# A change to a kernel

A Trainium2 kernel in raw Bass. Each change is traced through the code before it is run; then its result is given, and at the end why.

## The inputs

From the reference program:

~~~python
kernel_name = 'mk_macaron_d1_jaxref_r8_b58ce0'
_drawn_inputs = setup_inputs
def setup_inputs(seed: int=0):
    np.random.seed(seed)
    _w = jnp.asarray
    def _L0_attn_setup():
        import jax, jax.numpy as jnp
        import numpy as np
        D_MODEL, N_HEADS, N_KV, HEAD_DIM, D_LAT = (128, 8, 2, 128, 32)
        N_REP = N_HEADS // N_KV
        B, T = (2, 256)
        key = jax.random.key(seed)
        ks = jax.random.split(key, 8)
        s = lambda fan_in: 1.0 / np.sqrt(fan_in)
        return {'x': jax.random.normal(ks[0], (B, T, D_MODEL), jnp.float32), 'wq': jax.random.normal(ks[1], (D_MODEL, N_HEADS * HEAD_DIM), jnp.float32) * s(D_MODEL), 'wk_down': jax.random.normal(ks[2], (D_MODEL, N_KV * D_LAT), jnp.float32) * s(D_MODEL), 'wv_down': jax.random.normal(ks[3], (D_MODEL, N_KV * D_LAT), jnp.float32) * s(D_MODEL), 'wk_up': jax.random.normal(ks[4], (D_LAT, HEAD_DIM), jnp.float32) * s(D_LAT), 'wv_up': jax.random.normal(ks[5], (D_LAT, HEAD_DIM), jnp.float32) * s(D_LAT), 'wo': jax.random.normal(ks[6], (N_HEADS * HEAD_DIM, D_MODEL), jnp.float32) * s(N_HEADS * HEAD_DIM)}
    _L0_attn_in = _L0_attn_setup()
    def _L0_ffn_setup():
        import jax, jax.numpy as jnp
        import numpy as np
        TOP_K = 2
        EPS = 1e-10
        key = jax.random.key(seed)
        k1, k2, k3, k4 = jax.random.split(key, 4)
        B, S, H, E = (4, 256, 128, 8)
        tokens = jax.random.normal(k1, (B, S, H), dtype=jnp.float32)
        router_w = jax.random.normal(k2, (E, H), dtype=jnp.float32) * (1.0 / np.sqrt(H))
        router_b = jax.random.normal(k3, (E,), dtype=jnp.float32) * 0.01
        expert_weights = jax.random.normal(k4, (E, H, H), dtype=jnp.float32) * (1.0 / np.sqrt(H))
        return {'tokens': tokens, 'router_w': router_w, 'router_b': router_b, 'expert_weights': expert_weights}
    _L0_ffn_in = _L0_ffn_setup()
    _d = {'L0_attn_x': _L0_attn_in['x'], 'L0_attn_wq': _L0_attn_in['wq'], 'L0_attn_wk_down': _L0_attn_in['wk_down'], 'L0_attn_wv_down': _L0_attn_in['wv_down'], 'L0_attn_wk_up': _L0_attn_in['wk_up'], 'L0_attn_wv_up': _L0_attn_in['wv_up'], 'L0_attn_wo': _L0_attn_in['wo'], 'L0_ffn_router_w': _L0_ffn_in['router_w'], 'L0_ffn_router_b': _L0_ffn_in['router_b'], 'L0_ffn_expert_weights': _L0_ffn_in['expert_weights']}
    _x0 = _d['L0_attn_x']
    _d['L0_attn_x'] = jax.random.normal(jax.random.fold_in(jax.random.key(seed), 1), (4, 1024, 128), dtype=_x0.dtype)
    del _x0
    return _d
def setup_inputs(seed=0):
    import zlib
    import numpy as np
    out = dict(_drawn_inputs(seed))
    spreads = {}
    factors = {}
    for name, (base, spread) in spreads.items():
        noise = np.random.default_rng([zlib.crc32(name.encode()), seed]).standard_normal(out[name].shape)
        drawn = base * np.exp(spread * noise) if base else spread * noise
        out[name] = jnp.asarray(drawn.astype(out[name].dtype))
    for name, factor in factors.items():
        out[name] = (out[name] * factor).astype(out[name].dtype)
    return out
~~~

## The kernel

This version passes the check below. Parts that the changes do not touch are left out, as marked.

~~~python
from contextlib import ExitStack
import concourse.bass as bass
from concourse import mybir
F32 = mybir.dt.float32
F32R = mybir.dt.float32r
BF16 = mybir.dt.bfloat16
FP16 = mybir.dt.float16
ALU = mybir.AluOpType
ACT = mybir.ActivationFunctionType
AX = mybir.AxisListType
NB, T, D = 4, 1024, 128
P = 128
NT = T // P
CH = 512
NC = T // CH
TC = CH // P
NE = 8
NH, NKV, DL = 8, 2, 32
NR = NH // NKV
NU = NH * NC
SCALE = float(D) ** -0.5
LN_EPS = 1e-5
EPS = 1e-10
# ... lines 24 to 61 stand in the diff
    h, c = divmod(u, NC)
    return h * NBL + (TC - 1 if c == 0 else NBL - 1)
UNIT_ENDS = {last_block(u): u for u in range(NU)}
# ... lines 65 to 72 stand in the diff
def job_slot(j):
    return j * 3 // 2
JOB_AT = {job_slot(j): j for j in range(JOBS)}
ENTRIES = []
for _m in range(NS):
    if _m % NBL == MAX_LEAD - NBL - ROW_LEAD:
        ENTRIES.append(("row", _m // NBL - 1))
# ... lines 80 to 87 stand in the diff
    return not isinstance(b, int) or 0 <= b < NB
def need(engine, semaphore, value):
    if not isinstance(value, int) or value > 0:
        engine.wait_ge(semaphore, value)
# ... lines 92 to 112 left out
def macaron(nc, x, wq, wk_down, wv_down, wk_up, wv_up, wo, router_w, router_b, experts, out):
    ctx = ExitStack()
    with ctx:
        def sb(name, shape, dt=F32):
            return ctx.enter_context(nc.sbuf_tensor(name, shape, dt))
        def sem(name):
            return ctx.enter_context(nc.semaphore(name))
        def sems(name, n):
            return [sem(f"{name}{i}") for i in range(n)]
        bank = [ctx.enter_context(nc.psum_tensor(f"bank{i}", [P, CH], F32)) for i in range(8)]
# ... lines 123 to 127 left out
        half_power = sb("half_power", [P, NT])
# ... lines 129 to 140 left out
        down_hi = sb("down_hi", [P, 2 * NKV * DL], F32R)
        down_lo = sb("down_lo", [P, 2 * NKV * DL], F32R)
        we_hi = sb("we_hi", [P, NE * D], F32R)
        we_lo = sb("we_lo", [P, NE * D], F32R)
        rw_hi = sb("rw_hi", [P, NE], F32R)
        rw_lo = sb("rw_lo", [P, NE], F32R)
        wo_lat = sb("wo_lat", [P, NKV, D])
        x0 = sb("x0", [P, NT, D])
        x1 = sb("x1", [P, NT, D])
# ... lines 150 to 164 stand in the diff
        g_k = sb("g_k", [P, NT, NE])
# ... lines 166 to 173 stand in the diff
        k_lo = sb("k_lo", [NKV * DL, T], F32R)
# ... lines 175 to 191 stand in the diff
        const_step = sem("const_step")
        set_up = sem("set_up")
        prep_pe = sem("prep_pe")
# ... lines 195 to 197 left out
        bn_done = sems("bn_done", 3)
        stat_step = sems("stat_step", 3)
        rstd_step = sems("rstd_step", 3)
        xn_ready = sems("xn_ready", 3)
        xT_psum = sems("xT_psum", 3)
        xhi_ready = sems("xhi_ready", 3)
        xlo_ready = sems("xlo_ready", 3)
        logits_done = sems("logits_done", 2)
# ... lines 206 to 212 stand in the diff
        k_done = sem("k_done")
        v_done = sem("v_done")
        qhi_ready = sem("qhi_ready")
        qlo_ready = sem("qlo_ready")
# ... lines 217 to 223 stand in the diff
        m_merged = sem("m_merged")
        mT_psum = sem("mT_psum")
        mT_ready = sem("mT_ready")
        mlo_ready = sem("mlo_ready")
# ... lines 228 to 234 stand in the diff
        yT_ready = sem("yT_ready")
        attn_done = sem("attn_done")
        x2_ready = sem("x2_ready")
# ... lines 238 to 247 stand in the diff
            sp.dma_start(wk_up_sb[:], wk_up).then_inc(w_loaded, N_DMA)
            sp.dma_start(wv_up_sb[:], wv_up).then_inc(w_loaded, N_DMA)
            sp.dma_start(rw_sb[:], router_w).then_inc(w_loaded, N_DMA)
# ... lines 251 to 272 left out
            def slot(k, s):
# ... lines 274 to 281 left out
                if real(b):
                    if ls == STACK_1:
# ... lines 284 to 304 stand in the diff
        @block.gpsimd
        def _(pool):
            steps = [0]
            def step(ins):
                ins.then_inc(const_step, 1)
                steps[0] += 1
                pool.wait_ge(const_step, steps[0])
# ... lines 312 to 322 left out
            select(mask_kq[:], 0, [[1, P]], -1, ALU.is_ge, MASKED)
# ... lines 324 to 332 stand in the diff
                    h = ls // NBL
# ... lines 334 to 355 stand in the diff
            def copy(dst, src):
                return nc.scalar.activation(dst, src, ACT.Copy)
            act.wait_ge(w_loaded, 9 * N_DMA)
# ... lines 359 to 363 left out
            for n in range(2):
                act.wait_ge(prep_pe, 2 + n)
                copy(wqT[:, cols(n)], bank[1 + n][:]).then_inc(prep_act, 1)
            act.wait_ge(prep_pe, 4)
# ... lines 368 to 398 stand in the diff
            def slot(k, s):
                b, ls = at(k, s + ROW_LEAD)
# ... lines 401 to 407 left out
                if real(b):
# ... lines 409 to 411 left out
                    nc.scalar.activation(prob[:, ls % NP, 0:w], bank[ST + ls % NST][:, 0:w], ACT.Exp,
                                         scale=SCALE).then_inc(p_ready, 1)
            def front(b, s):
# ... lines 415 to 420 stand in the diff
                        need(act, stacked[h], b * N_DMA * (6 if h % NR == 0 else 3))
                    for c in range(NC):
                        act.wait_ge(k_done, b * NC + c + 1)
                        copy(k_hi[:, cols(c)], bank[FB + c][0:NKV * DL, :]).then_inc(khi_ready, 1)
                if 1 <= s - PROJ <= NKV * NC:
                    n = s - PROJ - 1
                    g, c = divmod(n, NC)
                    act.wait_ge(q_done, b * NKV * NC + n + 1)
# ... lines 429 to 435 stand in the diff
                if 0 <= n < NKV * NC:
                    g, c = divmod(n, NC)
                    act.wait_ge(yT_psum, b * NKV * NC + n + 1)
                    copy(yT[:, g, cols(c)], bank[FB + n % NFB][:]).then_inc(yT_ready, 1)
            def back(b, s):
# ... lines 441 to 446 stand in the diff
            V = nc.vector
# ... lines 448 to 457 stand in the diff
            dve.wait_ge(prep_act, 1)
            low(we_lo[:], we_sb[:], we_hi[:]).then_inc(prep_dve, 1)
            dve.wait_ge(prep_act, 2)
            low(down_lo[:], down_sb[:], down_hi[:]).then_inc(prep_dve, 1)
            dve.wait_ge(prep_act, 4)
            low(rw_lo[:], bank[0][:, 2 * DL:2 * DL + NE], rw_hi[:]).then_inc(prep_dve, 1)
# ... lines 464 to 475 stand in the diff
                        if n == 0:
                            dve.wait_ge(bn_done[l], (b + 1) * NT)
# ... lines 478 to 495 stand in the diff
                if n == 2:
# ... lines 497 to 504 stand in the diff
            logits = bank[FB][:, 0:NT * NE].rearrange("p (t e) -> p t e", t=NT)
            def routing(b, f, lo, hi):
                def step(n, op, *args, **kw):
                    if lo <= n < hi:
                        if n == 0:
                            dve.wait_ge(logits_done[f], b + 1)
                        else:
                            dve.wait_ge(gate_step[f], b * GATE_STEPS + n)
                        if n == 13:
                            dve.wait_ge(gate_exp[f], b + 1)
                        op(*args, **kw).then_inc(gate_step[f], 1)
# ... lines 516 to 537 left out
                step(19, V.tensor_scalar, r[6], r[5], EPS, 2.0, ALU.max, ALU.mult)
                step(20, V.reciprocal, r[6], r[6])
# ... lines 540 to 595 stand in the diff
                    u = UNIT_ENDS[ls]
# ... lines 597 to 609 stand in the diff
                if real(b) and ls % NBL == NBL - 1:
                    h = ls // NBL
                    dve.wait_ge(mx_red, b * NS + ls + 1)
# ... lines 613 to 615 left out
                if real(b):
                    h, (i, kc) = ls // NBL, MBLOCKS[ls % NBL]
                    w = min(CH, (i + 1) * P - kc * CH)
# ... lines 619 to 632 stand in the diff
            def front(b, s):
                if s == FRONT:
                    dve.wait_ge(x_loaded, (b + 1) * N_DMA)
# ... lines 636 to 642 stand in the diff
                        dve.wait_ge(khi_ready, b * NC + c + 1)
                        low(k_lo[:, cols(c)], bank[FB + c][0:NKV * DL, :], k_hi[:, cols(c)]).then_inc(klo_ready, 1)
                if 2 <= s - PROJ <= NKV * NC + 1:
                    n = s - PROJ - 2
                    g, c = divmod(n, NC)
# ... lines 648 to 654 stand in the diff
                    dve.wait_ge(attn_done, b * NC + c + 1)
# ... lines 656 to 660 left out
            def back(b, s):
                if s == BACK:
                    dve.wait_ge(x2_ready, (b + 1) * NC)
# ... lines 664 to 670 stand in the diff
            mm = nc.tensor.matmul
# ... lines 672 to 686 left out
            for h in range(NH):
                g, r = divmod(h, NR)
                last = mm(bank[4][r * DL:(r + 1) * DL, g * D:(g + 1) * D], upT[:, DL:2 * DL], wo_sb[:, h, :],
                          start=True, stop=True)
# ... lines 691 to 708 stand in the diff
                last.then_inc(xT_psum[l], 1)
            def three(dst, lhs, rhs):
                mm(dst, lhs[0], rhs[0], start=True, stop=False)
                mm(dst, lhs[0], rhs[1], start=False, stop=False)
# ... lines 713 to 733 stand in the diff
                what, i = ENTRIES[(n - 2) % len(ENTRIES)]
# ... lines 735 to 740 left out
            def maximum(b, ls):
# ... lines 742 to 749 left out
                if diagonal:
                    last = mm(into[:, w - P:w], ident_b[:], mask_qk[:], start=False, stop=True)
                last.then_inc(mx_done, 1)
# ... lines 753 to 785 stand in the diff
                b, ls = at(k, s + ROW_LEAD)
# ... lines 787 to 802 left out
                for back_by in range(PV_LAG + PV_HOLD, PV_LAG - 1, -1):
                    b, ls = at(k, s - back_by)
# ... lines 805 to 825 stand in the diff
                    if n in (1, 2):
                        pe.wait_ge(klo_ready, b * NC + n)
# ... lines 828 to 844 stand in the diff
                        pe.wait_ge(yT_ready, b * NKV * NC + 1)
                    for i in range(TC):
                        last = nc.tensor.transpose(bank[FB + n % NFB][:, i * P:(i + 1) * P],
# ... lines 848 to 850 left out
                if n == NKV * NC:
                    pe.wait_ge(yT_ready, (b + 1) * NKV * NC)
                    for c in range(NC):
                        for i in range(TC):
                            t = c * TC + i
                            for g in range(NKV):
                                last = mm(bank[FB + c + 1][:, i * D:(i + 1) * D], yT[:, g, t * P:(t + 1) * P],
                                          wo_lat[:, g, :], start=g == 0, stop=g == NKV - 1)
                        last.then_inc(attn_done, 1)
            def back(b, s):
# ... lines 861 to 868 stand in the diff
# ... lines 869 to 882 left out
~~~

## The check

Each version is built for the chip and then run in the instruction-level simulator with its race detector on. The run must end, and the outputs must be finite and agree with the reference within bounds. A version can fail by a data race, a semaphore race, a deadlock, NaN or inf, wrong values, a read of memory that it has not written, or a refusal by the build. The simulator fills memory that was never written with NaN and refuses most reads of bytes that still belong to an earlier tile.

## Change 1, to the kernel above

~~~diff
--- before.py
+++ after.py
@@ -24,38 +24,39 @@
 MASKED = -1e30
 MROW = 3 * DL
 KROWS = MROW + 2
-VCOLS = 3 * DL + 1
+VCOLS = DL + 1
 BLOCKS = [(c, j) for c in range(NC) for j in range(TC * (c + 1))]
 MBLOCKS = [(i, k) for i in range(NT) for k in range(i // TC + 1)]
 NBL = len(BLOCKS)
 NS = NH * NBL
 GS = NS // NKV
-MAX_LEAD = 22
-ROW_LEAD = 7
-PV_LAG = 4
+MAX_LEAD = 20
+ROW_LEAD = 6
+PV_LAG = 3
 PV_HOLD = 2
 NORM_LAG = PV_LAG + 1
 NP = 8
 NST = 2
 MX, ST, OB, FB = 0, 2, 4, 5
 NFB = 3
-CUT = 5
+CUT = 4
 JOIN = 5
 KEEP = 12
-FRONT = 11
-BACK = 62
-STACK_1, VPARTS_1 = 3, 3 + PV_LAG
-POWER, XN, XT, XLO = 4, 5, 6, 7
-LOGITS, ROUTE, Y, PICK = 9, 10, 11, 3
+FRONT = 5
+BACK = 39
+STACK_1, VALUES_1 = 3, 3 + PV_LAG
+POWER, XN, XT, XLO = 4, 6, 9, 10
+XT_STEP = 2
+LOGITS, ROUTE, PICK = 14, 16, 3
 ROUTE_SLOTS = 4
-LN1 = FRONT + Y + 28
-PROJ = LN1 + 9
+Y = [18, 34]
+LN1 = FRONT + Y[0] + 25
+PROJ = LN1 + XT + XT_STEP + 3
 STACK_0 = PROJ + 7
+HALF = NE // 2
 STAT_STEPS = 7
 GATE_STEPS = 25
 N_DMA = 16
-TILE_STEPS = NE + 1
-COMB = NT * TILE_STEPS
 JOBS = 2 * NT
 CONST_STEPS = 9
 def last_block(u):
@@ -65,8 +66,9 @@
 def offset(s):
     c, j = BLOCKS[s % NBL]
     return max(0, j - TC * c) * P
-def on_pool(s):
-    return s % 24 != 23
+def diagonal(s):
+    c, j = BLOCKS[s % NBL]
+    return j >= TC * c
 def values_slot(s):
     n = BLOCKS[s % NBL][1]
     return s + max(0, PV_HOLD - n) + PV_LAG
@@ -80,8 +82,6 @@
     ENTRIES.append(("block", _m))
 ENTRY = {e: n for n, e in enumerate(ENTRIES)}
 assert len(ENTRIES) % 2 == 0
-def splits(s, pool):
-    return sum(on_pool(i) == pool for i in range(s + 1))
 def at(k, s):
     return k + s // NS if s // NS else k, s % NS
 def real(b):
@@ -150,15 +150,15 @@
         x1_kept = sb("x1_kept", [P, NT, D])
         x2 = sb("x2", [P, NT, D])
         x3 = sb("x3", [P, NT, D])
-        stats = sb("stats", [P, NT, 6])
-        neg_mean = sb("neg_mean", [P, NT])
-        diff = sb("diff", [P, NT])
-        var_eps = sb("var_eps", [P, NT])
-        rstd = sb("rstd", [P, NT])
-        shift = sb("shift", [P, NT])
+        stats = sb("stats", [P, 3, NT, 6])
+        neg_mean = sb("neg_mean", [P, 3, NT])
+        diff = sb("diff", [P, 3, NT])
+        var_eps = sb("var_eps", [P, 3, NT])
+        rstd = sb("rstd", [P, 3, NT])
+        shift = sb("shift", [P, 3, NT])
         xn = sb("xn", [P, NT, D])
-        xT_hi = sb("xT_hi", [P, T], F32R)
-        xT_lo = sb("xT_lo", [P, T], F32R)
+        xT_hi = sb("xT_hi", [P, 2, T], F32R)
+        xT_lo = sb("xT_lo", [P, 2, T], F32R)
         g_l = sb("g_l", [P, NT, NE])
         g_s = sb("g_s", [P, NT, NE])
         g_e = sb("g_e", [P, NT, NE])
@@ -166,8 +166,10 @@
         g_1 = sb("g_1", [P, NT, NE])
         g_2 = sb("g_2", [P, NT, NE])
         g_r = sb("g_r", [P, 8, NT])
-        gate = sb("gate", [P, NT, NE])
-        odd_sum = sb("odd_sum", [P, 2, D])
+        gate = sb("gate", [P, 2, NT, NE])
+        dve_sum = sb("dve_sum", [P, 2, 2, D])
+        scaled = sb("scaled", [P, 2, 2, 2, D])
+        pair_sum = sb("pair_sum", [P, 2, 2, D])
         q_hi = sb("q_hi", [P, NKV, T], F32R)
         q_lo = sb("q_lo", [P, NKV, T], F32R)
         k_hi = sb("k_hi", [NKV * DL, T], F32R)
@@ -175,17 +177,14 @@
         q_stack = sb("q_stack", [KROWS, NH, T], F32R)
         k_stack = sb("k_stack", [KROWS, NKV, T], F32R)
         v_lat = sb("v_lat", [P, NT, NKV, DL])
-        v_parts = sb("v_parts", [P, NT, NKV, VCOLS + 1], BF16)
-        v_rest = sb("v_rest", [P, NT, DL])
+        v_use = sb("v_use", [P, NT, NKV, VCOLS])
         m_part = sb("m_part", [P, NH, 2, NT])
         m_fin = sb("m_fin", [P, NH, NT])
         mT = sb("mT", [NT, NH, P])
         mT_hi = sb("mT_hi", [NT, NH, P], F32R)
         mT_lo = sb("mT_lo", [NT, NH, P], F32R)
         prob = sb("prob", [P, NP, CH])
-        prob_lo = sb("prob_lo", [P, NP, CH], FP16)
         rden = sb("rden", [P, 2, TC])
-        o_sum = sb("o_sum", [P, 2, TC, DL])
         y_lat = sb("y_lat", [P, NT, NH, DL])
         yT = sb("yT", [P, NKV, T])
         w_loaded = sem("w_loaded")
@@ -206,7 +205,10 @@
         gate_step = sems("gate_step", 2)
         gate_exp = sems("gate_exp", 2)
         y_done = sems("y_done", 2)
-        comb = sems("comb", 2)
+        dve_picked = sems("dve_picked", 2)
+        act_picked = sems("act_picked", 2)
+        pair_step = sems("pair_step", 2)
+        tile_done = sems("tile_done", 2)
         stored = sem("stored")
         kept = sem("kept")
         q_done = sem("q_done")
@@ -217,7 +219,7 @@
         khi_ready = sem("khi_ready")
         klo_ready = sem("klo_ready")
         v_ready = sem("v_ready")
-        v_step = sems("v_step", NKV)
+        v_placed = sems("v_placed", NKV)
         stacked = sems("stacked", NH)
         mx_done = sem("mx_done")
         mx_red = sem("mx_red")
@@ -228,7 +230,6 @@
         m_row = sems("m_row", 2)
         st_done = sem("st_done")
         p_ready = sem("p_ready")
-        split_done = {True: sem("split_pool"), False: sem("split_dve")}
         pv_done = sem("pv_done")
         norm_step = sem("norm_step")
         yT_psum = sem("yT_psum")
@@ -238,10 +239,12 @@
         CREDIT = 1
         def per_expert(ap):
             return ap.unsqueeze(2).to_broadcast([P, NT, NE])
-        def upper_half(s, w):
-            return prob[:, s % NP, :].bitcast(BF16)[:, 1:2 * w:2]
         def cols(c):
             return slice(c * CH, (c + 1) * CH)
+        def others_tiles(b, f):
+            if f == 0:
+                return (b - 2) * NT + CREDIT
+            return min(b + 3, NB) * NT if isinstance(b, int) else (b + 3) * NT
         block = ctx.enter_context(nc.Block())
         @block.sync
         def _(sp):
@@ -284,21 +287,23 @@
                         stack(b, 1)
                     if ls == KEEP:
                         need(sp, x2_ready, b * NC)
-                        sp.wait_ge(comb[0], (b + 1) * COMB)
+                        sp.wait_ge(tile_done[0], (b + 1) * NT)
                         sp.dma_start(x1_kept[:], x1[:]).then_inc(kept, N_DMA)
             def front(b, s):
                 if s == FRONT:
-                    need(sp, comb[0], b * COMB)
-                    sp.dma_start(x0[:], x[bass.ds(b, 1)].rearrange("o (t p) d -> p (o t) d", p=P))\
+                    tokens = x[bass.ds(b, 1)].rearrange("o (t p) d -> p (o t) d", p=P)
+                    need(sp, tile_done[0], b * NT)
+                    sp.dma_start(x0[:], tokens)\
                         .then_inc(x_loaded, N_DMA)
                 if s == STACK_0:
                     stack(b, 0)
             def join(b, s):
                 pass
             def back(b, s):
-                if s == BACK + Y + job_slot(JOBS - 1) + PICK + 2:
-                    sp.wait_ge(comb[1], (b + 1) * COMB + CREDIT)
-                    sp.dma_start(out[bass.ds(b, 1)].rearrange("o (t p) d -> p (o t) d", p=P), x3[:])\
+                if s == BACK + Y[1] + job_slot(JOBS - 1) + PICK + 1:
+                    tokens = out[bass.ds(b, 1)].rearrange("o (t p) d -> p (o t) d", p=P)
+                    sp.wait_ge(tile_done[1], (b + 1) * NT + CREDIT)
+                    sp.dma_start(tokens, x3[:])\
                         .then_inc(stored, N_DMA)
             timeline(sp, slot, front, join, back)
             sp.wait_ge(stored, NB * N_DMA + CREDIT)
@@ -324,9 +329,30 @@
             assert steps[0] == CONST_STEPS
             def norm_power(b, l):
                 pool.wait_ge(stat_step[l], (b + 1) * STAT_STEPS)
-                nc.gpsimd.tensor_tensor(rstd[:], var_eps[:], half_power[:], ALU.pow).then_inc(rstd_step[l], 1)
+                nc.gpsimd.tensor_tensor(rstd[:, l], var_eps[:, l], half_power[:], ALU.pow).then_inc(rstd_step[l], 1)
                 pool.wait_ge(rstd_step[l], b * 2 + 1)
-                nc.gpsimd.tensor_tensor(shift[:], neg_mean[:], rstd[:], ALU.mult).then_inc(rstd_step[l], 1)
+                nc.gpsimd.tensor_tensor(shift[:, l], neg_mean[:, l], rstd[:, l], ALU.mult).then_inc(rstd_step[l], 1)
+            def finish_tile(b, f, t, dst):
+                if t == 0:
+                    if f == 1:
+                        pool.wait_ge(stored, b * N_DMA + CREDIT)
+                    else:
+                        need(pool, kept, b * N_DMA)
+                both = pair_sum[:, t % 2]
+                step = b * 2 * NT + 2 * t
+                pool.wait_ge(act_picked[f], (b * NT + t + 1) * HALF)
+                nc.gpsimd.tensor_tensor(both, scaled[:, t % 2, 0], scaled[:, t % 2, 1], ALU.add)\
+                    .then_inc(pair_step[f], 1)
+                pool.wait_ge(dve_picked[f], (b * NT + t + 1) * HALF)
+                pool.wait_ge(pair_step[f], step + 1)
+                nc.gpsimd.tensor_tensor(both, both, dve_sum[:, t % 2], ALU.add).then_inc(pair_step[f], 1)
+                pool.wait_ge(pair_step[f], step + 2)
+                nc.gpsimd.tensor_tensor(dst[:, t, :], pair_sum[:, t % 2, 0], pair_sum[:, t % 2, 1], ALU.add)\
+                    .then_inc(tile_done[f], 1)
+            def expert_piece(b, f, n, dst):
+                j = JOB_AT.get(n - PICK)
+                if j is not None and j % 2:
+                    finish_tile(b, f, j // 2, dst)
             def slot(k, s):
                 b, ls = at(k, s + ROW_LEAD)
                 if ls % NBL == 0 and real(b):
@@ -334,22 +360,18 @@
                     pool.wait_ge(mT_ready, b * 2 * NH + 2 * h + 2)
                     nc.gpsimd.tensor_tensor(mT_lo[:, h, :], mT[:, h, :], mT_hi[:, h, :].bitcast(F32),
                                             ALU.subtract).then_inc(mlo_ready, 1)
-                b, ls = at(k, s)
-                if real(b) and on_pool(ls):
-                    w = CH - offset(ls)
-                    pool.wait_ge(p_ready, b * NS + ls + 1)
-                    nc.gpsimd.tensor_tensor(prob_lo[:, ls % NP, 0:w], prob[:, ls % NP, 0:w],
-                                            upper_half(ls, w), ALU.subtract).then_inc(split_done[True], 1)
             def front(b, s):
                 if s == FRONT + POWER:
                     norm_power(b, 0)
                 if s == LN1 + POWER:
                     norm_power(b, 1)
+                expert_piece(b, 0, s - FRONT - Y[0], x1)
             def join(b, s):
                 pass
             def back(b, s):
                 if s == BACK + POWER:
                     norm_power(b, 2)
+                expert_piece(b, 1, s - BACK - Y[1], x3)
             timeline(pool, slot, front, join, back)
         @block.scalar
         def _(act):
@@ -368,31 +390,52 @@
             copy(aq_hi[:], bank[3][:, 0:NH * DL]).then_inc(prep_act, 1)
             act.wait_ge(prep_pe, 5)
             copy(wo_lat[:].rearrange("p g n -> p (g n)"), bank[4][:, 0:NKV * D]).then_inc(prep_act, 1)
-            def normalise(b, l, src, c):
-                if c == 0:
+            def normalise(b, l, src, n):
+                if n == 0:
                     act.wait_ge(rstd_step[l], b * 2 + 2)
-                for t in range(c * TC, (c + 1) * TC):
-                    nc.scalar.activation(xn[:, t, :], src[:, t, :], ACT.Identity, bias=shift[:, t:t + 1],
-                                         scale=rstd[:, t:t + 1]).then_inc(xn_ready[l], 1)
+                    if l == 0:
+                        need(act, xT_psum[1], b * NC)
+                    elif l == 1:
+                        act.wait_ge(xT_psum[0], (b + 1) * NC)
+                        need(act, xT_psum[2], (b - 1) * NC)
+                    else:
+                        act.wait_ge(xT_psum[0], min(b + 3, NB) * NC if isinstance(b, int) else (b + 3) * NC)
+                        act.wait_ge(xT_psum[1], min(b + 2, NB) * NC if isinstance(b, int) else (b + 2) * NC)
+                for t in range(2 * n, 2 * n + 2):
+                    nc.scalar.activation(xn[:, t, :], src[:, t, :], ACT.Identity, bias=shift[:, l, t:t + 1],
+                                         scale=rstd[:, l, t:t + 1]).then_inc(xn_ready[l], 1)
             def high_part(b, l, c):
                 if c == 0:
                     if l == 0:
                         need(act, v_done, b)
-                        need(act, y_done[1], (b - 2) * JOBS + CREDIT)
                     elif l == 1:
                         act.wait_ge(y_done[0], (b + 1) * JOBS)
-                    elif isinstance(b, int):
-                        act.wait_ge(v_done, min(b + 3, NB))
+                    else:
                         act.wait_ge(y_done[1], b * JOBS + CREDIT)
-                    else:
-                        act.wait_ge(v_done, b + 3)
                 act.wait_ge(xT_psum[l], b * NC + c + 1)
-                copy(xT_hi[:, cols(c)], bank[FB + c][:]).then_inc(xhi_ready[l], 1)
+                copy(xT_hi[:, l // 2, cols(c)], bank[FB + c][:]).then_inc(xhi_ready[l], 1)
             def norm_piece(b, l, src, n):
-                if n in (XN, XN + 1):
+                if 0 <= n - XN < NT // 2:
                     normalise(b, l, src, n - XN)
-                if n in (XT, XT + 1):
-                    high_part(b, l, n - XT)
+                if n in (XT, XT + XT_STEP):
+                    high_part(b, l, (n - XT) // XT_STEP)
+            def expert_piece(b, f, n):
+                j = JOB_AT.get(n - PICK)
+                if j is None or j % 2 == 0:
+                    return
+                t = j // 2
+                if t == 0:
+                    act.wait_ge(gate_step[f], (b + 1) * GATE_STEPS)
+                    need(act, tile_done[1 - f], others_tiles(b, f))
+                if t < 2:
+                    need(act, tile_done[f], b * NT + f * CREDIT)
+                else:
+                    act.wait_ge(tile_done[f], b * NT + t - 1 + f * CREDIT)
+                act.wait_ge(y_done[f], b * JOBS + j + 1 + f * CREDIT)
+                for i in range(HALF):
+                    nc.scalar.activation(scaled[:, t % 2, i // 2, i % 2, :], bank[FB + j % NFB][:, i * D:(i + 1) * D],
+                                         ACT.Copy, scale=gate[:, f, t, HALF + i:HALF + i + 1])\
+                        .then_inc(act_picked[f], 1)
             def gate_exponent(b, f):
                 act.wait_ge(gate_step[f], b * GATE_STEPS + 3)
                 nc.scalar.activation(g_e[:], g_s[:], ACT.Exp).then_inc(gate_exp[f], 1)
@@ -415,6 +458,7 @@
                 norm_piece(b, 0, x0, s - FRONT)
                 if s == FRONT + ROUTE:
                     gate_exponent(b, 0)
+                expert_piece(b, 0, s - FRONT - Y[0])
                 norm_piece(b, 1, x1, s - LN1)
                 if s == PROJ:
                     for h in range(NH):
@@ -429,7 +473,7 @@
                     copy(q_hi[:, g, cols(c)], bank[FB + (n + 2) % NFB][:]).then_inc(qhi_ready, 1)
                 if s == PROJ + NKV * NC + 1:
                     act.wait_ge(v_done, b + 1)
-                    need(act, v_step[1], b * 4)
+                    need(act, v_placed[1], b)
                     copy(v_lat[:].rearrange("p t g l -> p (t g l)"), bank[FB][:]).then_inc(v_ready, 1)
             def join(b, s):
                 n = s - JOIN
@@ -441,6 +485,7 @@
                 norm_piece(b, 2, x2, s - BACK)
                 if s == BACK + ROUTE:
                     gate_exponent(b, 1)
+                expert_piece(b, 1, s - BACK - Y[1])
             timeline(act, slot, front, join, back)
         @block.vector
         def _(dve):
@@ -448,10 +493,10 @@
             for e in range(NE):
                 V.memset(rank[:, e:e + 1], float(NE - e)).then_inc(set_up, 1)
             V.memset(m_part[:], -3e38).then_inc(set_up, 1)
-            V.memset(v_parts[:, :, :, VCOLS - 1:VCOLS], 1.0).then_inc(set_up, 1)
+            V.memset(v_use[:, :, :, DL:VCOLS], 1.0).then_inc(set_up, 1)
             V.memset(k_stack[MROW:KROWS, :, :].bitcast(F32), -1.0).then_inc(set_up, 1)
             V.memset(g_r[:, 0, :], 0.0).then_inc(y_done[1], CREDIT)
-            V.memset(g_r[:, 1, :], 0.0).then_inc(comb[1], CREDIT)
+            V.memset(g_r[:, 1, :], 0.0).then_inc(tile_done[1], CREDIT)
             V.memset(g_r[:, 2, :], 0.0).then_inc(stored, CREDIT)
             def low(dst, src, hi):
                 return V.tensor_tensor(dst, src, hi.bitcast(F32), ALU.subtract)
@@ -464,12 +509,12 @@
             dve.wait_ge(prep_act, 7)
             low(aq_lo[:], bank[3][:, 0:NH * DL], aq_hi[:]).then_inc(prep_dve, 1)
             dve.wait_ge(set_up, NE + 3)
-            dve.wait_ge(comb[1], CREDIT)
+            dve.wait_ge(tile_done[1], CREDIT)
             dve.wait_ge(y_done[1], CREDIT)
             dve.wait_ge(stored, CREDIT)
             def halves(l, src, tiles):
                 for t in tiles:
-                    V.bn_stats(stats[:, t, :], src[:, t, :]).then_inc(bn_done[l], 1)
+                    V.bn_stats(stats[:, l, t, :], src[:, t, :]).then_inc(bn_done[l], 1)
             def statistics(b, l, lo, hi):
                 def step(n, op, *args, **kw):
                     if lo <= n < hi:
@@ -478,18 +523,18 @@
                         else:
                             dve.wait_ge(stat_step[l], b * STAT_STEPS + n)
                         op(*args, **kw).then_inc(stat_step[l], 1)
-                mean_e, sq_e, mean_o, sq_o = (stats[:, :, i] for i in (1, 2, 4, 5))
-                step(0, V.tensor_tensor, neg_mean[:], mean_e, mean_o, ALU.add)
-                step(1, V.tensor_tensor, diff[:], mean_e, mean_o, ALU.subtract)
-                step(2, V.tensor_tensor, diff[:], diff[:], diff[:], ALU.mult)
-                step(3, V.tensor_tensor, var_eps[:], sq_e, sq_o, ALU.add)
-                step(4, V.tensor_scalar, diff[:], diff[:], 0.25, LN_EPS, ALU.mult, ALU.add)
-                step(5, V.scalar_tensor_tensor, out=var_eps[:], in0=var_eps[:], scalar=1.0 / D, in1=diff[:],
+                mean_e, sq_e, mean_o, sq_o = (stats[:, l, :, i] for i in (1, 2, 4, 5))
+                step(0, V.tensor_tensor, neg_mean[:, l], mean_e, mean_o, ALU.add)
+                step(1, V.tensor_tensor, diff[:, l], mean_e, mean_o, ALU.subtract)
+                step(2, V.tensor_tensor, diff[:, l], diff[:, l], diff[:, l], ALU.mult)
+                step(3, V.tensor_tensor, var_eps[:, l], sq_e, sq_o, ALU.add)
+                step(4, V.tensor_scalar, diff[:, l], diff[:, l], 0.25, LN_EPS, ALU.mult, ALU.add)
+                step(5, V.scalar_tensor_tensor, out=var_eps[:, l], in0=var_eps[:, l], scalar=1.0 / D, in1=diff[:, l],
                      op0=ALU.mult, op1=ALU.add)
-                step(6, V.tensor_scalar, neg_mean[:], neg_mean[:], -0.5, None, ALU.mult)
+                step(6, V.tensor_scalar, neg_mean[:, l], neg_mean[:, l], -0.5, None, ALU.mult)
             def low_part(b, l, c):
                 dve.wait_ge(xhi_ready[l], b * NC + c + 1)
-                low(xT_lo[:, cols(c)], bank[FB + c][:], xT_hi[:, cols(c)]).then_inc(xlo_ready[l], 1)
+                low(xT_lo[:, l // 2, cols(c)], bank[FB + c][:], xT_hi[:, l // 2, cols(c)]).then_inc(xlo_ready[l], 1)
             def norm_piece(b, l, src, n):
                 if l != 1 and n in (0, 1):
                     halves(l, src, range(n * TC, (n + 1) * TC))
@@ -497,8 +542,8 @@
                     statistics(b, l, 0, 4)
                 if n == 3:
                     statistics(b, l, 4, STAT_STEPS)
-                if n in (XLO, XLO + 1):
-                    low_part(b, l, n - XLO)
+                if n in (XLO, XLO + XT_STEP):
+                    low_part(b, l, (n - XLO) // XT_STEP)
             r = [g_r[:, i, :] for i in range(8)]
             rank_b = rank[:].unsqueeze(1).to_broadcast([P, NT, NE])
             bias_b = rb_sb[:].unsqueeze(1).to_broadcast([P, NT, NE])
@@ -540,56 +585,37 @@
                 step(21, V.tensor_scalar, r[7], r[5], EPS, 1.0, ALU.mult, ALU.add)
                 step(22, V.tensor_tensor, r[7], r[7], r[6], ALU.mult)
                 step(23, V.tensor_tensor, r[7], r[7], r[4], ALU.mult)
-                step(24, V.tensor_tensor, gate[:], g_l[:], per_expert(r[7]), ALU.mult)
-            def combine(b, f, j, src, dst):
-                t, half = divmod(j, 2)
-                done = b * COMB + f * CREDIT + t * TILE_STEPS
-                if j == 0:
+                step(24, V.tensor_tensor, gate[:, f], g_l[:], per_expert(r[7]), ALU.mult)
+            def combine(b, f, j, src):
+                t = j // 2
+                if t == 0:
                     dve.wait_ge(gate_step[f], (b + 1) * GATE_STEPS)
-                    if f == 1:
-                        dve.wait_ge(stored, b * N_DMA + CREDIT)
+                    need(dve, tile_done[1 - f], others_tiles(b, f))
+                if t < 2:
+                    need(dve, tile_done[f], b * NT + f * CREDIT)
+                else:
+                    dve.wait_ge(tile_done[f], b * NT + t - 1 + f * CREDIT)
+                dve.wait_ge(y_done[f], b * JOBS + j + 1 + f * CREDIT)
+                for e in range(HALF):
+                    y = bank[FB + j % NFB][:, e * D:(e + 1) * D]
+                    w = gate[:, f, t, e:e + 1]
+                    acc = dve_sum[:, t % 2, e % 2, :]
+                    if e >= 2:
+                        dve.wait_ge(dve_picked[f], (b * NT + t) * HALF + e - 1)
+                    if e == 1:
+                        ins = V.tensor_scalar(acc, y, w, None, ALU.mult)
                     else:
-                        need(dve, kept, b * N_DMA)
-                dve.wait_ge(y_done[f], b * JOBS + j + 1 + f * CREDIT)
-                for e in range(NE // 2):
-                    ee = half * NE // 2 + e
-                    if ee >= 2:
-                        dve.wait_ge(comb[f], done + ee - 1)
-                    y = bank[FB + j % NFB][:, e * D:(e + 1) * D]
-                    w = gate[:, t, ee:ee + 1]
-                    odd = odd_sum[:, t % 2, :]
-                    if ee == 1:
-                        ins = V.tensor_scalar(odd, y, w, None, ALU.mult)
-                    else:
-                        acc = odd if ee % 2 else dst[:, t, :]
-                        ins = V.scalar_tensor_tensor(out=acc, in0=y, scalar=w, in1=acc if ee else src[:, t, :],
+                        ins = V.scalar_tensor_tensor(out=acc, in0=y, scalar=w, in1=acc if e else src[:, t, :],
                                                      op0=ALU.mult, op1=ALU.add)
-                    ins.then_inc(comb[f], 1)
-            def finish_tile(b, f, t, dst):
-                dve.wait_ge(comb[f], b * COMB + f * CREDIT + t * TILE_STEPS + NE)
-                V.tensor_tensor(dst[:, t, :], dst[:, t, :], odd_sum[:, t % 2, :], ALU.add).then_inc(comb[f], 1)
+                    ins.then_inc(dve_picked[f], 1)
             def expert_piece(b, f, n, src, dst):
-                if n - PICK in JOB_AT:
-                    combine(b, f, JOB_AT[n - PICK], src, dst)
-                j = JOB_AT.get(n - PICK - 1)
-                if j is not None and j % 2:
-                    finish_tile(b, f, j // 2, dst)
-                j = JOB_AT.get(n - PICK - 2)
+                j = JOB_AT.get(n - PICK)
+                if j is not None and j % 2 == 0:
+                    combine(b, f, j, src)
+                j = JOB_AT.get(n - PICK - 3)
                 if j is not None and j % 2 and f == 0:
-                    dve.wait_ge(comb[0], b * COMB + (j // 2 + 1) * TILE_STEPS)
+                    dve.wait_ge(tile_done[0], b * NT + j // 2 + 1)
                     halves(1, dst, [j // 2])
-            def value_parts(b, g):
-                part = [v_parts[:, :, g, n * DL:(n + 1) * DL] for n in range(3)]
-                if g == 0:
-                    dve.wait_ge(v_ready, b + 1)
-                need(dve, pv_done, (b - 1) * NS + (g + 1) * GS)
-                V.tensor_copy(part[0], v_lat[:, :, g, :]).then_inc(v_step[g], 1)
-                dve.wait_ge(v_step[g], b * 4 + 1)
-                V.tensor_tensor(v_rest[:], v_lat[:, :, g, :], part[0], ALU.subtract).then_inc(v_step[g], 1)
-                dve.wait_ge(v_step[g], b * 4 + 2)
-                V.tensor_copy(part[1], v_rest[:]).then_inc(v_step[g], 1)
-                dve.wait_ge(v_step[g], b * 4 + 3)
-                V.tensor_tensor(part[2], v_rest[:], part[1], ALU.subtract).then_inc(v_step[g], 1)
             def slot(k, s):
                 b, ls = at(k, s - NORM_LAG)
                 if real(b) and ls in UNIT_ENDS:
@@ -597,13 +623,11 @@
                     h, c = divmod(u, NC)
                     dve.wait_ge(pv_done, b * NS + ls + 1)
                     o = bank[OB][:, 0:TC * VCOLS].rearrange("p (t v) -> p t v", t=TC)
-                    V.tensor_reduce(out=o_sum[:, u % 2], in_=o[:, :, 0:3 * DL].rearrange("p t (n l) -> p t l n", n=3),
-                                    op=ALU.add, axis=AX.X).then_inc(norm_step, 1)
-                    V.reciprocal(rden[:, u % 2, :], o[:, :, 3 * DL]).then_inc(norm_step, 1)
-                    dve.wait_ge(norm_step, b * 3 * NU + 3 * u + 2)
+                    V.reciprocal(rden[:, u % 2, :], o[:, :, DL]).then_inc(norm_step, 1)
+                    dve.wait_ge(norm_step, b * 2 * NU + 2 * u + 1)
                     if u == 0:
                         need(dve, yT_psum, b * NKV * NC)
-                    V.tensor_tensor(y_lat[:, c * TC:(c + 1) * TC, h, :], o_sum[:, u % 2],
+                    V.tensor_tensor(y_lat[:, c * TC:(c + 1) * TC, h, :], o[:, :, 0:DL],
                                     rden[:, u % 2, :].unsqueeze(2).to_broadcast([P, TC, DL]), ALU.mult)\
                         .then_inc(norm_step, 1)
                 b, ls = at(k, s + MAX_LEAD - 1)
@@ -619,14 +643,13 @@
                     dve.wait_ge(mx_done, b * NS + ls + 1)
                     V.reduce_max(m_part[:, h, kc, i:i + 1], bank[MX + ENTRY["block", ls] % 2][:, 0:w], AX.X).then_inc(mx_red, 1)
                 b, ls = at(k, s)
-                if real(b) and not on_pool(ls):
-                    w = CH - offset(ls)
-                    dve.wait_ge(p_ready, b * NS + ls + 1)
-                    V.tensor_tensor(prob_lo[:, ls % NP, 0:w], prob[:, ls % NP, 0:w], upper_half(ls, w),
-                                    ALU.subtract).then_inc(split_done[False], 1)
-                b, ls = at(k, s)
-                if real(b) and ls == VPARTS_1:
-                    value_parts(b, 1)
+                if real(b) and ls == VALUES_1:
+                    place_values(b, 1)
+            def place_values(b, g):
+                if g == 0:
+                    dve.wait_ge(v_ready, b + 1)
+                need(dve, pv_done, (b - 1) * NS + (g + 1) * GS)
+                V.tensor_copy(v_use[:, :, g, 0:DL], v_lat[:, :, g, :]).then_inc(v_placed[g], 1)
             def route_slice(b, f, n):
                 per = -(-GATE_STEPS // ROUTE_SLOTS)
                 routing(b, f, n * per, min(GATE_STEPS, (n + 1) * per))
@@ -636,7 +659,7 @@
                 norm_piece(b, 0, x0, s - FRONT)
                 if 0 <= s - FRONT - ROUTE < ROUTE_SLOTS:
                     route_slice(b, 0, s - FRONT - ROUTE)
-                expert_piece(b, 0, s - FRONT - Y, x0, x1)
+                expert_piece(b, 0, s - FRONT - Y[0], x0, x1)
                 norm_piece(b, 1, x1, s - LN1)
                 if s == PROJ + 1:
                     for c in range(NC):
@@ -648,7 +671,7 @@
                     dve.wait_ge(qhi_ready, b * NKV * NC + n + 1)
                     low(q_lo[:, g, cols(c)], bank[FB + (n + 2) % NFB][:], q_hi[:, g, cols(c)]).then_inc(qlo_ready, 1)
                 if s == STACK_0:
-                    value_parts(b, 0)
+                    place_values(b, 0)
             def join(b, s):
                 c = s - JOIN - NKV * NC - 1
                 if 0 <= c < NC:
@@ -664,7 +687,7 @@
                 norm_piece(b, 2, x2, s - BACK)
                 if 0 <= s - BACK - ROUTE < ROUTE_SLOTS:
                     route_slice(b, 1, s - BACK - ROUTE)
-                expert_piece(b, 1, s - BACK - Y, x2, x3)
+                expert_piece(b, 1, s - BACK - Y[1], x2, x3)
             timeline(dve, slot, front, join, back)
         @block.tensor
         def _(pe):
@@ -691,18 +714,19 @@
             last.then_inc(prep_pe, 1)
             pe.wait_ge(prep_act, 8)
             pe.wait_ge(prep_dve, 4)
+            def layer_read(f, batches):
+                need(pe, dve_picked[f], batches * NT * HALF)
+                need(pe, act_picked[f], batches * NT * HALF)
             def transposes(b, l, c):
                 if l == 0 and c == 0:
-                    need(pe, comb[1], (b - 2) * COMB + CREDIT)
                     need(pe, v_ready, b)
                     need(pe, qlo_ready, b * NKV * NC)
                     need(pe, x2_ready, (b - 1) * NC)
-                if l == 2 and c == 0 and isinstance(b, int):
-                    need(pe, comb[1], b * COMB + CREDIT)
+                if l == 1 and c == 0:
+                    need(pe, gate_step[1], (b - 2) * GATE_STEPS + 1)
+                if l == 2 and c == 0:
+                    layer_read(0, min(b + 3, NB) if isinstance(b, int) else b + 3)
                     pe.wait_ge(x2_ready, (b + 1) * NC)
-                if l == 2 and c == 0 and not isinstance(b, int):
-                    pe.wait_ge(v_ready, b + 3)
-                    pe.wait_ge(qlo_ready, (b + 3) * NKV * NC)
                 pe.wait_ge(xn_ready[l], b * NT + (c + 1) * TC)
                 for i in range(TC):
                     last = nc.tensor.transpose(bank[FB + c][:, i * P:(i + 1) * P], xn[:, c * TC + i, :], ident[:])
@@ -713,21 +737,26 @@
                 return mm(dst, lhs[1], rhs[0], start=False, stop=True)
             def both(hi, lo, *at):
                 return hi[at], lo[at]
-            def x_part(t):
-                return both(xT_hi, xT_lo, slice(None), slice(t * P, (t + 1) * P))
+            def x_part(f, t):
+                return both(xT_hi, xT_lo, slice(None), f, slice(t * P, (t + 1) * P))
             def router(b, f, l):
                 pe.wait_ge(xlo_ready[l], (b + 1) * NC)
                 for t in range(NT):
-                    last = three(bank[FB][:, t * NE:(t + 1) * NE], x_part(t), (rw_hi[:], rw_lo[:]))
+                    last = three(bank[FB][:, t * NE:(t + 1) * NE], x_part(f, t), (rw_hi[:], rw_lo[:]))
                 last.then_inc(logits_done[f], 1)
             def expert_products(b, f, j):
                 t, half = divmod(j, 2)
                 if j >= NFB:
-                    t0, half0 = divmod(j - NFB, 2)
-                    pe.wait_ge(comb[f], b * COMB + f * CREDIT + t0 * TILE_STEPS + (half0 + 1) * NE // 2)
+                    t, half = divmod(j - NFB, 2)
+                    pe.wait_ge(act_picked[f] if half else dve_picked[f], (b * NT + t + 1) * HALF)
+                    t, half = divmod(j, 2)
                 elif j == 0:
                     pe.wait_ge(gate_step[f], b * GATE_STEPS + 1)
-                three(bank[FB + j % NFB][:], x_part(t), both(we_hi, we_lo, slice(None), cols(half)))\
+                    if f == 1:
+                        batches = min(b + 3, NB) if isinstance(b, int) else b + 3
+                        pe.wait_ge(v_ready, batches)
+                        pe.wait_ge(qlo_ready, batches * NKV * NC)
+                three(bank[FB + j % NFB][:], x_part(f, t), both(we_hi, we_lo, slice(None), cols(half)))\
                     .then_inc(y_done[f], 1)
             def bank_of(b, entry):
                 n = ENTRY[entry]
@@ -753,33 +782,26 @@
             def scores(b, ls):
                 h, (c, j) = ls // NBL, BLOCKS[ls % NBL]
                 off = offset(ls)
-                w = CH - off
-                diagonal = j >= TC * c
                 if ls % NBL == 0:
                     pe.wait_ge(m_row[h % 2], (b * NH // 2 + h // 2 + 1) * 2 * N_DMA)
                 need(pe, p_ready, b * NS + ls - NST + 1)
-                last = mm(bank[ST + ls % NST][:, 0:w], k_stack[:, h // NR, j * P:(j + 1) * P],
-                          q_stack[:, h, c * CH + off:(c + 1) * CH], start=True, stop=not diagonal)
-                if diagonal:
+                last = mm(bank[ST + ls % NST][:, 0:CH - off], k_stack[:, h // NR, j * P:(j + 1) * P],
+                          q_stack[:, h, c * CH + off:(c + 1) * CH], start=True, stop=not diagonal(ls))
+                if diagonal(ls):
                     last = mm(bank[ST + ls % NST][:, 0:P], ident_b[:], mask_kq[:], start=False, stop=True)
                 last.then_inc(st_done, 1)
             def values(b, ls):
                 h, (c, j) = ls // NBL, BLOCKS[ls % NBL]
                 off = offset(ls)
-                w = CH - off
                 first, final = j == 0, ls in UNIT_ENDS
                 if ls % GS == 0:
-                    pe.wait_ge(v_step[ls // GS], (b + 1) * 4)
-                mine = on_pool(ls)
-                pe.wait_ge(split_done[mine], b * splits(NS - 1, mine) + splits(ls, mine))
+                    pe.wait_ge(v_placed[ls // GS], b + 1)
+                pe.wait_ge(p_ready, b * NS + ls + 1)
                 if first:
-                    need(pe, norm_step, (b * NU + h * NC + c) * 3)
-                v = v_parts[:, j, h // NR, 0:VCOLS]
-                hi = upper_half(ls, w)
+                    need(pe, norm_step, (b * NU + h * NC + c) * 2)
                 for n, i in enumerate(range(off // P, TC)):
-                    acc = bank[OB][:, i * VCOLS:(i + 1) * VCOLS]
-                    mm(acc, hi[:, n * P:(n + 1) * P], v, start=first and i == 0, stop=False, skip_group_check=True)
-                    last = mm(acc, prob_lo[:, ls % NP, n * P:(n + 1) * P], v, start=False,
+                    last = mm(bank[OB][:, i * VCOLS:(i + 1) * VCOLS], prob[:, ls % NP, n * P:(n + 1) * P],
+                              v_use[:, j, h // NR, :], start=first and i == 0,
                               stop=final and i == TC - 1, skip_group_check=True)
                 last.then_inc(pv_done, 1)
             def slot(k, s):
@@ -805,21 +827,21 @@
                     if real(b) and values_slot(ls) == ls + back_by:
                         values(b, ls)
             def norm_piece(b, l, n):
-                if n in (XT, XT + 1):
-                    transposes(b, l, n - XT)
+                if n in (XT, XT + XT_STEP):
+                    transposes(b, l, (n - XT) // XT_STEP)
             def front(b, s):
                 norm_piece(b, 0, s - FRONT)
                 if s == FRONT + LOGITS:
                     router(b, 0, 0)
-                if s - FRONT - Y in JOB_AT:
-                    expert_products(b, 0, JOB_AT[s - FRONT - Y])
+                if s - FRONT - Y[0] in JOB_AT:
+                    expert_products(b, 0, JOB_AT[s - FRONT - Y[0]])
                 norm_piece(b, 1, s - LN1)
                 nk = NKV * DL
                 if s == PROJ:
                     pe.wait_ge(xlo_ready[1], (b + 1) * NC)
                     for c in range(NC):
                         three(bank[FB + c][0:nk, :], (down_hi[:, 0:nk], down_lo[:, 0:nk]),
-                              both(xT_hi, xT_lo, slice(None), cols(c))).then_inc(k_done, 1)
+                              both(xT_hi, xT_lo, slice(None), 0, cols(c))).then_inc(k_done, 1)
                 if 1 <= s - PROJ <= NKV * NC:
                     n = s - PROJ - 1
                     g, c = divmod(n, NC)
@@ -828,17 +850,19 @@
                     elif n == 3:
                         pe.wait_ge(qlo_ready, b * NKV * NC + 1)
                     three(bank[FB + (n + 2) % NFB][:], both(aq_hi, aq_lo, slice(None), slice(g * P, (g + 1) * P)),
-                          both(xT_hi, xT_lo, slice(None), cols(c))).then_inc(q_done, 1)
+                          both(xT_hi, xT_lo, slice(None), 0, cols(c))).then_inc(q_done, 1)
                 if s == PROJ + NKV * NC + 1:
                     pe.wait_ge(qlo_ready, b * NKV * NC + 2)
                     for t in range(NT):
-                        last = three(bank[FB][:, t * nk:(t + 1) * nk], x_part(t), (down_hi[:, nk:], down_lo[:, nk:]))
+                        last = three(bank[FB][:, t * nk:(t + 1) * nk], x_part(0, t), (down_hi[:, nk:], down_lo[:, nk:]))
                     last.then_inc(v_done, 1)
             def join(b, s):
                 n = s - JOIN
                 if n == 0:
-                    pe.wait_ge(norm_step, (b + 1) * NU * 3)
-                    need(pe, comb[1], b * COMB + CREDIT)
+                    pe.wait_ge(norm_step, (b + 1) * NU * 2)
+                    need(pe, tile_done[1], b * NT + CREDIT)
+                    pe.wait_ge(v_ready, min(b + 2, NB) if isinstance(b, int) else b + 2)
+                    pe.wait_ge(qlo_ready, (min(b + 2, NB) if isinstance(b, int) else b + 2) * NKV * NC)
                 if 0 <= n < NKV * NC:
                     g, c = divmod(n, NC)
                     if n == NFB:
@@ -861,8 +885,8 @@
                 norm_piece(b, 2, s - BACK)
                 if s == BACK + LOGITS:
                     router(b, 1, 2)
-                if s - BACK - Y in JOB_AT:
-                    expert_products(b, 1, JOB_AT[s - BACK - Y])
+                if s - BACK - Y[1] in JOB_AT:
+                    expert_products(b, 1, JOB_AT[s - BACK - Y[1]])
             timeline(pe, slot, front, join, back)
 _INS = ["L0_attn_x", "L0_attn_wq", "L0_attn_wk_down", "L0_attn_wv_down", "L0_attn_wk_up", "L0_attn_wv_up",
         "L0_attn_wo", "L0_ffn_router_w", "L0_ffn_router_b", "L0_ffn_expert_weights"]
~~~

### Trace

**Step 1, the hunks in order.**
- Constants: `VCOLS` 97 to 33; leads, `CUT`, `FRONT` 5, `BACK` 39; `XN, XT, XLO` 6, 9, 10; `XT_STEP` 2; `Y = [18, 34]`; `LN1 = FRONT + Y[0] + 25`; `PROJ`, `STACK_0`, `HALF` 4. `TILE_STEPS` and `COMB` go.
- `on_pool` and `splits` removed, `diagonal(s)` added.
- Buffers: statistics tiles gain an axis of 3; `xT_hi`/`xT_lo` and `gate` an axis of 2; new `dve_sum`, `scaled`, `pair_sum`, `v_use`; `odd_sum`, `v_parts`, `v_rest`, `prob_lo`, `o_sum` go.
- Semaphores: `comb` becomes `dve_picked`, `act_picked`, `pair_step`, `tile_done`; `v_step` becomes `v_placed`; `split_done` goes.
- `others_tiles` added; SP waits move to `tile_done`.
- Pool: probability split removed, `finish_tile` and `expert_piece` added.
- ACT: `normalise` by two tiles per slot with new waits, `high_part` by layer, `expert_piece` for odd jobs.
- DVE: credit moves to `tile_done[1]`; layer-indexed statistics; `combine` for even jobs; `halves(1, ...)` at `PICK + 3`; `value_parts` becomes `place_values`; normalisation takes two steps.
- PE: `layer_read`, new waits in `transposes`, split waits in `expert_products`, one fp32 product per value tile, new waits at `join`.

**Step 2, sizes and slots.** `NBL` = 4 + 8 = 12, `NS` = 96, `JOBS` = 16. `job_slot(j)` = `j * 3 // 2` gives 0, 1, 3, 4, 6, 7, ..., 19 (j=13), 21 (j=14), 22 (j=15). The front expert products start at slot 5 + 18 = 23 and job 15 is at 45; its pick is at 48. `LN1` = 5 + 18 + 25 = 48. `PROJ` = 48 + 9 + 2 + 3 = 62, `STACK_0` = 69. The body of `timeline` is left out; its `front`, `join` and `back` callbacks take (b, s), and the printed code only makes sense with s ascending.

**Step 3, entries.** `_m % NBL == 20 - 12 - 6` = 2 yields eight rows, plus 96 blocks, if lines left between add nothing else: 104, even. The assertion holds.

**Step 4, the value path.** Is `v_use` fully written before PE reads it? Column 32 gets the memset of 1.0 under `set_up`, columns 0..31 `V.tensor_copy(v_use[:, :, g, 0:DL], ...)` with `v_placed[g]`, and PE waits `v_placed[ls // GS]` at `b + 1`. `prob` and `v_use` are both fp32, an operand pair in one dtype. The accumulator occupies 4 * 33 = 132 fp32 columns of one bank; only `first and i == 0` starts, so the remaining columns find clear bits and overwrite, as the Trainium skill's PSUM page describes for groups on disjoint columns. The denominator is at column `DL`, which `V.reciprocal(..., o[:, :, DL])` reads. `norm_step` rises 2 per unit, and PE waits multiples of 2. Consistent.

**Step 5, the combination arithmetic.** ACT fills `scaled[:, t % 2, i // 2, i % 2, :]` for i = 0..3 with experts 4..7. DVE leaves source + e0 + e2 in `dve_sum[..., 0]` and e1 + e3 in the other. Pool adds the two [P, 2, D] halves of `scaled`, adds `dve_sum`, then both parities. The eight experts and the source each enter once. Pool touches SBUF only. `pair_step` counts 2 per tile, equal to `b * 2 * NT + 2 * t`.

**Step 6, reuse of those buffers.** For t=2, ACT and DVE wait `tile_done[f]` ≥ `b * NT + 1 + f * CREDIT`, so tile 0 is finished before parity 0 is rewritten; for t=7 they wait for 6 tiles, so tile 5 is finished. At t=0 `others_tiles` covers the other layer. The credit on `tile_done[1]` comes from DVE, and DVE waits it before any pick that would let Pool increment, so the increments are ordered.

**Step 7, layer-indexed `xT`.** `l // 2` is 0, 0, 1; `x_part(f, t)` indexes f, and the projections use 0. For l=0 `v_done` b guards the overwrite, for l=1 `y_done[0]`, for l=2 `y_done[1]` at `b * JOBS + CREDIT`. Each names the last reader of that index.

**Step 8, the second normalisation's statistics.** When are the eight `bn_stats` of `x1` issued, and when are they awaited? Both are on DVE. The producer is in `expert_piece`:
`j = JOB_AT.get(n - PICK - 3)`, then for odd j and f == 0 `dve.wait_ge(tile_done[0], ...)` and `halves(1, dst, [j // 2])`, which increments `bn_done[1]`.
With n = s - 23, tile t of job j is issued at s = 23 + 6 + `job_slot(j)`:
- tile 0 (j=1, slot 1): s = 30;
- tile 3 (j=7, slot 10): s = 39;
- tile 6 (j=13, slot 19): s = 48;
- tile 7 (j=15, slot 22): s = 51.

The consumer is `norm_piece(b, 1, x1, s - LN1)`: `if n == 2:` calls `statistics(b, l, 0, 4)`, at s = 48 + 2 = 50. Its step 0 executes `dve.wait_ge(bn_done[l], (b + 1) * NT)`.

For b = 0 the wait asks for 8 on `bn_done[1]`. By slot 50 DVE has issued tiles 0 to 6, seven increments. The eighth comes from an instruction DVE issues at slot 51, behind the wait.

**Step 9, can something else meet that wait?** `bn_done[l]` is incremented in `halves` only. `norm_piece` skips l == 1 in its own call, `if l != 1 and n in (0, 1)`. No credit is given to it. Order of calls within one slot does not help, since the two are in different slots, 50 and 51. The old constants had the opposite order: `halves` at `PICK + 2`, slot 22 + 22 + 3 + 2 = 49, with the statistics at `LN1` + 2 = 50 + 2 = 52. The change moved `halves` one slot later in the pipeline and brought `LN1` from offset 28 to 25, so the statistics are at offset 27 and the last `halves` at offset 28.

The engine's own queue is FIFO, as the Trainium skill's engine notes on queues state, so DVE cannot pass its own wait. DVE halts for ever; `stat_step[1]` never starts, Pool's `norm_power(b, 1)` waits, ACT's `normalise` for l=1 waits on `rstd_step[1]`, PE on `xn_ready[1]`, SP on later stacks.

**Step 10, the remaining places.** The back layer's statistics use `halves` at n = 0 and 1 of its own `norm_piece`, ahead of n = 2, so no such inversion exists there. The first layer is the same. PE's bank reuse at slot 57 is guarded for a real earlier back by `gate_step[1]` at `(b - 2) * GATE_STEPS + 1`. Nothing printed shows an illegal operand or a reduced-precision accumulation that the builder would refuse, and the net buffer change is a decrease: `prob_lo` and `v_parts` outweigh the additions.

**Step 11, forecast.** The self-wait on DVE in the first batch's second normalisation is certain on every schedule, given ascending slots. No race or wrong value was found ahead of it. The run is expected to stop with DVE waiting on `bn_done[1]` for 8 while it stands at 7.

Verdict before the run: it deadlocks (chance of passing: 3 in 100).

### Result

The version deadlocked.

~~~text
DeadlockException: Deadlock detected!
simulate(): machine quiescent with 59 timeline(s) still parked — deadlock:
  core 0 I-1031: parked on SemWait { wait: SyncWait { sync_type: semaphore, id: 114, ant_name: Some("rstd_step1"), wait_mode: sem_ge_imm, wait_value: Some(2), wait_reg: None }, receive_overhead_ns: 4 }
  core 0 I-2980: parked on SemWait { wait: SyncWait { sync_type: semaphore, id: 108, ant_name: Some("bn_done1"), wait_mode: sem_ge_imm, wait_value: Some(8), wait_reg: None }, receive_overhead_ns: 7 }
  core 0 I-403: parked on SemWait { wait: SyncWait { sync_type: semaphore, id: 111, ant_name: Some("stat_step1"), wait_mode: sem_ge_imm, wait_value: Some(7), wait_reg: None }, receive_overhead_ns: 35 }
[cut]
~~~

## Trying a fix

Steps 8 and 9 found it: I-2980 is DVE's wait for 8 on `bn_done1`, at slot 50, before the slot-51 `halves` that supplies the eighth. Restoring delay 2 puts both in slot 50, where `expert_piece` precedes `norm_piece`, and keeps the shortened `LN1`.

~~~diff
--- before.py
+++ after.py
@@ -613,5 +613,5 @@
                 if j is not None and j % 2 == 0:
                     combine(b, f, j, src)
-                j = JOB_AT.get(n - PICK - 3)
+                j = JOB_AT.get(n - PICK - 2)
                 if j is not None and j % 2 and f == 0:
                     dve.wait_ge(tile_done[0], b * NT + j // 2 + 1)
~~~

Tile 7's `halves` is now issued at slot 50, ahead of the statistics in the same `front` call. Its `tile_done[0]` wait depends on Pool at slot 48, whose picks come from DVE at 47 and ACT at 48, so no new cycle appears. One slot of slack is lost, no count changes. The main risk is a second fault, hidden so far, in the new bank or `xn` waits of later batches. Chance of passing: 77 in 100.

The patched version passed the check.

The run confirms that the order of the last `halves` and the statistics was the only fault the check met; the feared faults in later batches did not appear, and the patched version was not run on a chip. The patch cures the fault. It gives up one slot of delay between Pool's finished tile and DVE's read. `LN1` with 26 in place of 25 would restore this order too (not run), giving up a slot of the earlier start instead.

## Why change 1 failed

An engine that waits for a count which only its own instructions raise needs every increment of that count earlier in its program. The Trainium skill makes VectorE's queue strict FIFO, so an increment placed behind the wait cannot arrive. Before the change a margin of three slots kept that order. A chip would hang too (not run): by the code no other instruction raises `bn_done[1]`.

The trace in hindsight. The forecast was right, and step 8 decided it. The printed part of the message also shows two of the downstream waits that step 9 named, Pool's and ACT's.

Step 10 is false in "the net buffer change is a decrease: `prob_lo` and `v_parts` outweigh the additions". Per partition those two free 8192 + 3136 = 11328 bytes, and with `v_rest`, `odd_sum` and `o_sum` 14400. The additions come to 19456, so the change is an increase of 5056 bytes.

The ascending slots of step 2 rested on the left-out `timeline`; the results support them. Step 3's reservation about lines left between was needless: the kernel's lines and the diff together print every line that fills `ENTRIES`, and the count is 104. That the patched version passed shows that the larger total fits.

To carry over. When a software-pipelined kernel's slot constants are retuned, recompute for the last job the slot of each semaphore increment and of the wait for the full count; where both sit on one in-order engine, the increment must come first in its program, call order inside a shared slot included.
